# A change to a kernel

A Trainium2 kernel in raw Bass. Each change is traced through the code before it is run; then its result is given, and at the end why.

## The inputs

From the reference program:

~~~python
kernel_name = 'mk_conv_attn_hybrid_d4_conv_nchw256_r4_ad93f4'
~~~

The reference program's inputs, by name, type and shape:

~~~text
x: float32 [8, 64, 16, 16]
L0_conv_w_qkv: float32 [192, 64, 1, 1]
L0_conv_w_dw: float32 [192, 1, 5, 5]
L0_conv_w_pw: float32 [192, 8, 1, 1]
L0_conv_w_proj: float32 [64, 128, 1, 1]
L0_conv_bn_gamma: float32 [64]
L0_conv_bn_beta: float32 [64]
L0_conv_bn_mean: float32 [64]
L0_conv_bn_var: float32 [64]
L1_conv_weight: float32 [64, 64, 3, 3]
L2_attn_Wcq: float32 [64, 24]
L2_attn_q_norm_w: float32 [24]
L2_attn_Wq_nope: float32 [24, 512]
L2_attn_Wq_rope: float32 [24, 256]
L2_attn_Wckv: float32 [64, 32]
L2_attn_kv_norm_w: float32 [32]
L2_attn_Wk_nope: float32 [32, 512]
L2_attn_Wv: float32 [32, 512]
L2_attn_Wk_rope: float32 [64, 16]
L2_attn_W_imp: float32 [64, 1]
L2_attn_Wsel_k: float32 [64, 768]
L2_attn_Wsel_v: float32 [64, 512]
L2_attn_Wwin_k: float32 [64, 768]
L2_attn_Wwin_v: float32 [64, 512]
L2_attn_Wgate: float32 [64, 3]
L2_attn_Wproj: float32 [512, 64]
L2_ffn_router_w: float32 [8, 64]
L2_ffn_w1: float32 [8, 64, 64]
L2_ffn_b1: float32 [8, 64]
L2_ffn_w2: float32 [8, 64, 64]
L2_ffn_b2: float32 [8, 64]
L3_attn_w_qkv: float32 [64, 384]
L3_attn_w_out: float32 [128, 64]
L3_attn_b_out: float32 [64]
L3_ffn_Wr: float32 [64, 8]
L3_ffn_br: float32 [8]
L3_ffn_W1: float32 [8, 64, 128]
L3_ffn_b1: float32 [8, 128]
L3_ffn_W2: float32 [8, 128, 64]
L3_ffn_b2: float32 [8, 64]
L3_ffn_gamma: float32 [64]
L3_ffn_beta: float32 [64]
~~~

## The kernel

This version passes the check below. Parts that the changes do not touch are left out, as marked.

~~~python
from contextlib import ExitStack
import numpy as np
import concourse.bass as bass
from concourse import mybir
ALU = mybir.AluOpType
ACT = mybir.ActivationFunctionType
AX = mybir.AxisListType
F32 = mybir.dt.float32
BF16 = mybir.dt.bfloat16
P = 128
B, C, H, W = 8, 64, 16, 16
T = H * W
NT = T // P
PITCH = 20
HEADS, NOPE, ROPE, VDIM = 16, 32, 16, 32
CQ, CKV = 24, 32
HD = NOPE + ROPE
KEEP, WINDOW = 128, 32
# ... lines 19 to 22 left out
HB = HEADS * BR
HALF = HEADS // 2
ROW = 64
# ... lines 26 to 34 left out
PREP = dict(dw_kv=26, dw_q=26, wi_kv=64, wi_q=64, pw_kv=128, pw_q=64, conv1=5 * 64,
            wkn_t=HEADS * CKV)
EARLY = dict(pairmean=128, w_q0=64, w_kv0=128, proj0=128, bn=4, blk8=128, ident=128)
LATE = dict(nw=1, w_v1=512, w_v=512, w_p=4 * 64,
# ... lines 39 to 41 left out
            w_small=68, w_kr=128, qtab=T, w_q=HEADS * 128, w_k=HEADS * 128)
FINAL = dict(f1=E * FF, fb1=E, f2=E * C, fb2=C, gamma=C, beta=C)
MASKS = dict(identb=128, causal_s=128, band_s=128, band_s1=BAND, causal_t=128, band_t=128, band_t0=BAND)
def offsets(table):
    at, out = 0, {}
    for name, n in table.items():
        out[name] = (at, n)
        at += n
    return out, at
def build(nc, x_in, prep_in, early_in, late_in, masks_in, final_in, y_out):
    ctx = ExitStack()
    with ctx:
        def sb(name, shape, dt=F32):
            return ctx.enter_context(nc.sbuf_tensor(name, shape, dt))
        sems = {}
        def S(name):
            if name not in sems:
                sems[name] = ctx.enter_context(nc.semaphore("s_" + name))
            return sems[name]
        eo, en = offsets(EARLY)
        lo, ln = offsets(LATE)
        mo, mn = offsets(MASKS)
        early = sb("early", [P, en])
        late_n = lo["w_small"][0]
        late = sb("late", [P, late_n])
# ... lines 67 to 70 left out
        kq = sb("kq", [P, HALF, WIDE])
        toks = sb("toks", [P, 7, HEADS, ROW])
# ... lines 73 to 75 left out
        def cst(name):
            for table, tile in ((eo, early), (lo, late), (mo, masks), (po, prep), (fo, final)):
# ... lines 78 to 86 left out
        ties = cst("ties").rearrange("p (t m) -> p t m", t=NT)
        first8 = cst("first8").rearrange("p (e j) -> p e j", e=E)
        conv1 = cst("conv1").rearrange("p (n m) -> p n m", n=len(PAIRS3))
        dw_kv, dw_q = cst("dw_kv"), cst("dw_q")
        wkn_t = cst("wkn_t").rearrange("p (h m) -> p h m", h=HEADS)
        w_v1, w_v = cst("w_v1"), cst("w_v")
        max_b = masks[:, P:P + 2 * P + BAND]
        score_b = masks[:, P + 2 * P + BAND:P + 4 * P + 2 * BAND]
# ... lines 95 to 100 stand in the diff
        ropes = sb("ropes", [P, NT, 2, HALF, 8])
        wc_kv = sb("wc_kv", [P, 13, P])
        wc_q = sb("wc_q", [P, 13, C])
        bin1 = sb("bin1", [P, 5, C])
        binn = sb("binn", [P, 5, C])
        bnc = sb("bnc", [P, 4])
        half = sb("half", [P, 1])
        onesk = sb("onesk", [P, BR, 32])
        meank = sb("meank", [P, P])
# ... lines 110 to 141 left out
        ta = sb("ta", [P, 2, NT, 2, HALF, 8])
        tb = sb("tb", [P, 2, NT, 2, HALF, 8])
        cnH = sb("cnH", [P, T])
        xnH = sb("xnH", [P, T])
        selH = sb("selH", [P, KEEP])
# ... lines 147 to 155 left out
        v1 = sb("v1", [P, NT, HEADS * VDIM])
        vw = sb("vw", [P, NT, HEADS * VDIM])
        vs = sb("vs", [P, HEADS * VDIM])
# ... lines 159 to 172 left out
        cmp_, cmq_ = keep5[:, 0:NT, :], keep5[:, NT:2 * NT, :]
        yb = sb("yb", [P, NT, E * C])
        ysum = sb("ysum", [P, NT, C])
        t3 = sb("t3", [P, NT, C])
        q3 = sb("q3", [P, T])
        srow = o0
        kv3, kvq = [yb[:, i, :].rearrange("p (t g d) -> p t g d", t=NT, d=16) for i in range(2)]
        yb = yb[:, :, :].rearrange("p t (e c) -> p t e c", e=E)
# ... lines 181 to 188 stand in the diff
        kqf = kq[:, :, :].rearrange("p k n -> p (k n)")
        toksf = toks[:, :, :, :].rearrange("p s h d -> p (s h d)")
        prf = pr[:, :, :, :].rearrange("p a b n -> p (a b n)")
        YE = 4 * T
        y4s = [(kqf if i < B - 1 else prf)[:, i % (B - 1) * YE:(i % (B - 1) + 1) * YE]
               .rearrange("p (g x t) -> p g x t", g=2, x=2) for i in range(B)]
        hfb = [toksf[:, fn + i * YE:fn + (i + 1) * YE].rearrange("p (e t) -> p e t", e=4) for i in range(4)]
        x4c = [toksf[:, fn + 4 * YE + i * T:fn + 4 * YE + (i + 1) * T] for i in range(2)]
        at = YE
        lr, rw, load, rt = [prf[:, at + i * E:at + i * E + (E if i < 3 else 12)] for i in range(4)]
        at += 5 * E
        r8, r8b, wdiag = [prf[:, at + i * E * E:at + (i + 1) * E * E].rearrange("p (a b) -> p a b", a=E)
                          for i in range(3)]
        at += 3 * E * E
        wpick = prf[:, at:at + B * E].rearrange("p (n e) -> p n e", e=4)
        wpart = prf[:, at + B * E:at + B * E + 2 * B]
        at += B * E + 2 * B
        wsel = prf[:, at:at + 2 * B * 32].rearrange("p (n c) -> p n c", c=32)
        eye = prf[:, at + 2 * B * 32:at + 2 * B * 32 + 32]
        own = prf[:, at + 2 * B * 32 + 32:at + 2 * B * 32 + 36]
# ... lines 209 to 216 left out
        def bank(name, banks=1):
            return ctx.enter_context(nc.psum_tensor(name, [P, 512] if banks == 1 else [P, banks, 512], F32))
        ring, heads = bank("ring", 2), bank("heads", 2)
        PV = bank("pv")
        wide = [ring[:, 0, :], ring[:, 1, :], heads[:, 0, :], heads[:, 1, :]]
        SA, SB_, SC = bank("side_a"), bank("side_b"), bank("side_c")
# ... lines 223 to 226 left out
        PAIRS = HEADS // 2
        PARTS = 2 * PAIRS
        VALUES = ("v1", "vs", "vw")
        PROJECTED = [(kind, half_) for half_ in range(2) for kind in ("q", "w", "k1", "s")]
        ROTATED = [(kind, half_) for half_ in range(2) for kind in ("q", "w", "s")]
        SLOT = dict(k1=0, w=2, s=4, q=5)
# ... lines 233 to 235 left out
        VALUE_AT = {2: "v1", 3: "vs", 4: "vw"}
        PROJECT_AT = {8 * half_ + 4 + i: (kind, half_) for half_ in range(2) for i, kind in
                      enumerate(("q", "w", "k1", "s"))}
# ... lines 239 to 255 left out
        ORDER = ('filled', 'scored', 'early', 'maxed', 'late', 'turned', 'weighed')
# ... lines 257 to 285 left out
        def each(units, t):
            return [(n, unit) for n in range(B) for unit in units(n, t)]
# ... lines 288 to 312 left out
        def run(name, fronts, backs, restart=None, ahead=None, **hooks):
            for t in TIMES:
                if restart is not None and t % ROUNDS == 0:
                    restart()
                for part in ORDER:
                    if part in hooks:
                        hooks[part](t)
                        continue
                    for n in range(B if part in ("early", "late") else 0):
                        if 2 * (t - FRONT_AT[n]) + (part == "late") in FRONT_SLOTS[name]:
                            next(fronts[n], None)
                        if 2 * (t - REST_AT[n]) + (part == "late") in BACK_SLOTS[name]:
                            next(backs[n], None)
                    if ahead is not None and part in ("early", "late"):
                        forward(name, ahead, 2 * (t - REST_AT[-1]) + (part == "late"))
        def hidden_of(u, j):
            return (heads, ring)[u % 2][:, j % 2, j // 2 * T:(j // 2 + 1) * T]
        def y4_bank(u):
            return (SB_, SC)[u % 2] if u < BEFORE_OUT else PV
# ... lines 332 to 334 left out
        def _(sp):
            sp.dma_start(prep, prep_in).then_inc(S("prep"), 16)
            sp.dma_start(early[:, :], early_in).then_inc(S("early"), 16)
            for half_ in range(2):
                sp.dma_start(xin[half_ * C:(half_ + 1) * C, :], x_in[0]).then_inc(S("x_loaded"), 16)
            a = lo["qtab"][0]
            sp.dma_start(qtab, late_in[:, a:a + T]).then_inc(S("turned_tables"), 16)
            sp.dma_start(late[:, :], late_in[:, 0:late_n]).then_inc(S("late"), 16)
            a = lo["w_small"][0]
            sp.dma_start(w_sm[:, 0:68], late_in[:, a:a + 68]).then_inc(S("small_weights"), 16)
# ... lines 345 to 361 stand in the diff
                    sp.dma_start(final[0:C, :], final_in[0:C, :]).then_inc(S("final"), 16)
                    sp.dma_start(final[C:P, 0:E * FF], final_in[0:C, 0:E * FF]).then_inc(S("final"), 16)
                    sp.dma_start(final[C:P, E * FF:fn], final_in[C:P, E * FF:fn]).then_inc(S("final"), 16)
                    a = fo["fb2"][0]
                    for j in range(4):
                        for g in range(2):
                            sp.dma_start(fb4[32 * j:32 * j + 32, g, :],
                                         final_in[4 * g + j:4 * g + j + 1, a:a + C].rearrange("o (x c) -> c (o x)", x=2),
                                         allow_slow_non_contiguous=True)\
                                .then_inc(S("final"), 16)
                for n in range(B - 1):
                    if t == FRONT_AT[n] + 3:
                        sp.wait_ge(S("x_free"), n + 1)
                        for half_ in range(2):
                            sp.dma_start(xin[half_ * C:(half_ + 1) * C, :], x_in[n + 1])\
                                .then_inc(S("x_loaded"), 16)
                for n, g in each(sums, t):
                    sp.wait_ge(S("inverted"), n * 4 + g + 1)
                    sp.dma_start(scale_out, rden[:, :]).then_inc(S("scale_stored"), 16)
                    sp.wait_ge(S("scale_stored"), n * 64 + 16 * g + 16)
                    for j in range(4):
                        sp.dma_start(scale[32 * j:32 * j + 32, :, :], scale_out[32 * j:32 * j + BR, :].unsqueeze(0)
                                     .broadcast_to((32, BR, T))).then_inc(S("scale_loaded"), 16)
            for b in range(B):
                sp.wait_ge(S("y_copied"), b + 1)
                sp.dma_start(y_out[b], yc[b % 2]).then_inc(S(f"y_stored{b % 2}"), 16)
            for parity in range(2):
                sp.wait_ge(S(f"y_stored{parity}"), 16 * (B // 2))
        @block.gpsimd
        def _(pool):
# ... lines 392 to 431 left out
            def add_branches(of, g):
                pool.wait_ge(S("branch_out"), of * 12 + 3 * g + 3)
                if g == 0 and of > 0:
                    pool.wait_ge(S("attn_out"), of)
                nc.gpsimd.tensor_tensor(oT[:, g, :], ob[:, g % 2, 0, :], ob[:, g % 2, 1, :], ALU.add)\
                    .then_inc(S("pool_add"), 1)
                pool.wait_ge(S("pool_add"), of * 4 + g + 1)
# ... lines 439 to 444 left out
            def rope_k1(n):
# ... lines 446 to 448 left out
                for d in range(2):
                    a = nc.gpsimd.tensor_tensor(
                        toks[:, 0:2, :, NOPE + 8 * d:NOPE + 8 * d + 8],
                        ka[:, :, d, :].unsqueeze(2).broadcast_to((P, NT, HEADS, 8)),
                        kb[:, :, 1 - d, :].unsqueeze(2).broadcast_to((P, NT, HEADS, 8)), ALU.add)
                a.then_inc(S("k1_roped"), 1)
            def filled(t):
# ... lines 456 to 458 left out
                for n, (kind, k) in each(fills, t):
                    if kind == "V" or PROJECTED[k] not in ROTATED:
                        continue
                    i = ROTATED.index(PROJECTED[k])
                    name, half_ = PROJECTED[k]
                    tokens = 1 if name == "s" else NT
                    at = SLOT[name]
                    pool.wait_ge(S("rope_parts"), n * len(ROTATED) + i + 1)
                    for d in range(2):
                        a = nc.gpsimd.tensor_tensor(
                            toks[:, at:at + tokens, half_ * HALF:half_ * HALF + HALF, NOPE + 8 * d:NOPE + 8 * d + 8],
                            ta[:, i % 2, 0:tokens, d, :, :], tb[:, i % 2, 0:tokens, 1 - d, :, :], ALU.add)
# ... lines 471 to 479 left out
        def _(pe):
# ... lines 481 to 487 left out
            for i in range(13):
                m = pe.matmul((SA, SB_)[i // 8][:, (i % 8) * C:(i % 8 + 1) * C],
# ... lines 490 to 495 left out
            def transpose_tok(src, dst, col, done):
                pe.sem_inc(S("pe_gap"), 1)
                for t in range(NT):
                    m = pe.transpose(dst[0:C, col + t * P:col + (t + 1) * P], src[:, t, :], ident)
                m.then_inc(S(done), 1)
            def front(n, mean_bank=SA):
# ... lines 502 to 551 left out
                pe.sem_inc(S("pe_gap"), 1)
# ... lines 553 to 568 left out
                for t in range(NT):
                    pe.matmul(SA[:, 172:172 + BR], meank[:, :], sm[:, t, 64:64 + BR], start=(t == 0),
# ... lines 571 to 582 left out
                pe.matmul(SA[:, 1:2], meank[:, :], gs[:, 7:8], start=False, stop=True)\
# ... lines 584 to 590 left out
            def back(n, image):
# ... lines 592 to 595 left out
                for t in range(NT):
                    for g in range(4):
                        m = pe.matmul(SC[:, t * C:(t + 1) * C], oT[:, g, t * P:(t + 1) * P], w_p[:, g, :],
# ... lines 599 to 602 left out
                transpose_tok(xp, SB_, 0, "xn2_turned")
                yield
                after(n, "xnT2")
                for t in range(NT):
                    m = pe.matmul(SB_[:, t * E:(t + 1) * E], xpT[:, t * P:(t + 1) * P], cst("r2"),
                                  start=True, stop=True)
                m.then_inc(S("logits"), 1)
                for i in range(2):
                    m = pe.matmul(SC[:, i * T:(i + 1) * T], w1[:, i, :], xpT[:, :], start=True, stop=True)
# ... lines 612 to 614 left out
                for i in range(2):
                    m = pe.matmul(SB_[:, i * T:(i + 1) * T], w1[:, 2 + i, :], xpT[:, :], start=True, stop=True)
# ... lines 617 to 619 left out
                for t in range(NT):
                    for i in range(4):
                        m = pe.matmul((SC, SB_)[t][:, i * P:(i + 1) * P], hm[:, i, t * P:(t + 1) * P], w2[:, i, :],
# ... lines 623 to 626 left out
                transpose_tok(xp, SB_, 0, "xn3_turned")
                yield
                after(n, "xnT3")
                pe.matmul(SC[:, 0:T], cst("q3"), xpT[:, :], start=True, stop=True).then_inc(S("q3_out"), 1)
                for t in range(NT):
                    m = pe.matmul(SB_[:, t * T:(t + 1) * T], xpT[:, t * P:(t + 1) * P], cst("kv3"),
# ... lines 633 to 637 left out
                for t in range(NT):
                    m = pe.matmul(SC[:, 0:P], kvf[:, t, P:2 * P], kvf[:, t, 0:P], start=(t == 0),
# ... lines 640 to 642 left out
                after(n, "dots_masked")
                pe.matmul(SC[:, P:P + C], dT[:, :], cst("out3"), start=True, stop=True).then_inc(S("dots_out"), 1)
                yield
                after(n, "m3")
                for t in range(NT):
                    m = pe.matmul(SB_[:, t * C:(t + 1) * C], q3[:, t * P:(t + 1) * P], m3[:, :],
                                  start=True, stop=True)
                m.then_inc(S("attn3"), 1)
# ... lines 651 to 657 stand in the diff
            next(first_front)
            pe.wait_ge(S("late"), 16)
            pe.wait_ge(S("convolution"), 1)
            for h in range(HEADS):
                m = pe.matmul(heads[32:64, 0, h * NOPE:(h + 1) * NOPE], wkn_t[0:NOPE, h, :], ident[0:NOPE, 0:NOPE],
                              start=True, stop=True)
            pe.wait_ge(S("turned_tables"), 16)
            for t in range(NT):
                m = pe.transpose(heads[:, 1, t * P:(t + 1) * P], qtab[:, t * P:(t + 1) * P], ident)
# ... lines 667 to 673 stand in the diff
                    pe.wait_ge(S("exp_done"), n * PARTS + k + 1)
                if kind == "T":
                    pe.wait_ge(S("turned"), n * PAIRS + k + 1)
                if kind == "F":
                    pe.wait_ge(S("q_kept"), n * PAIRS + k + 1)
                if kind == "V":
                    pe.wait_ge(S("v_kept"), n * 3 + k + 1)
                if kind in ("A", "B"):
                    pe.wait_ge(S("maxima"), n * PARTS + 2 * k + (kind == "B") + 1)
                if kind == "H":
                    pe.wait_ge(S("nope_kept"), n * len(PROJECTED) + k + 1)
# ... lines 685 to 714 stand in the diff
                    pe.wait_ge(S("nope_kept"), of * len(PROJECTED) + k + 4)
                    pe.wait_ge(S("roped"), of * len(ROTATED) + k // 4 * 3 + 3)
                    pe.wait_ge(S("k1_roped"), of + 1)
                for slot_ in range(7):
                    m = pe.transpose(ring[:, slot_ // 4, slot_ % 4 * P:(slot_ % 4 + 1) * P],
                                     toks[:, slot_, 2 * k:2 * k + 2, :].rearrange("p h d -> p (h d)"), ident)
                m.then_inc(S("turn"), 1)
            def turn_query(k, of):
                pe.wait_ge(S("maxima"), of * PARTS + 2 * k + 2)
# ... lines 724 to 728 left out
            def max_scores(kind, k, of):
                if kind == "A":
                    pe.wait_ge(S("turned_bf16"), of * PAIRS + k + 1)
                    pieces = [(2 * P, 0, KS, P), (3 * P, 1, KS, P), (0, 1, K1, 2 * P)]
                else:
                    for j in range(2):
                        pe.matmul(heads[:, j, 0:2 * P + BAND], identb, max_b, start=True, stop=False)
                    pieces = [(0, 0, K1, P), (P, 0, KW, P), (2 * P, 1, KW + T - BAND, BAND)]
                for at, qt, key0, keys in pieces:
                    for j in range(2):
                        rows = slice(ROW * j, ROW * j + HD)
                        m = pe.matmul(heads[:, j, at:at + keys], kqb[rows, k % 2, Q + qt * P:Q + (qt + 1) * P],
                                      kqb[rows, k % 2, key0:key0 + keys], start=kind == "A",
                                      stop=at >= 2 * P)
                if kind == "A":
                    for j in range(2):
                        m = pe.matmul(heads[:, j, P:2 * P], identb, max_b[:, 0:P], start=False, stop=True)
                m.then_inc(S("max_scores"), 1)
            def scores(image, r):
# ... lines 748 to 755 left out
                for at, key0, q_, nq in pieces:
                    for j in range(2):
                        rows = slice(ROW * j, ROW * j + ROW)
                        m = pe.matmul(ring[:, j, at:at + nq], kq[rows, k, key0:key0 + P],
                                      kq[rows, k, Q + q_:Q + q_ + nq], start=r % 2 == 0, stop=at > P)
# ... lines 761 to 767 left out
            def denominators(of, g):
                pe.wait_ge(S("exp_done"), of * PARTS + 4 * (g + 1))
                if g or of:
                    pe.wait_ge(S("branch_out"), of * 12 + 3 * g)
# ... lines 772 to 778 left out
            def weigh(of, u):
                g, br = u // 3, u % 3
                if br == 0:
                    pe.wait_ge(S("inverted"), of * 4 + g + 1)
                    if g == 0:
                        pe.wait_ge(S("v_kept"), of * 3 + 3)
                else:
                    pe.wait_ge(S("branch_out"), of * 12 + u)
                pieces = {0: [(v1, 0, 0, T, 0, 0), (v1, 1, P, T, 1, 0)], 1: [(vs, None, 0, T, 0, T)],
                          2: [(vw, 1, P, T, 1, P), (vw, 0, P, BAND, 1, 3 * P), (vw, 0, 0, P, 1, 2 * P)]}[br]
                for i, (vals, t, q_, end, part, a) in enumerate(pieces):
                    for j in range(4):
                        cols = slice((4 * g + j) * VDIM, (4 * g + j + 1) * VDIM)
                        m = pe.matmul(PV[32 * j:32 * j + 32, q_:end], vals[:, cols] if t is None else vals[:, t, cols],
# ... lines 793 to 819 left out
            def turn_in(image):
# ... lines 821 to 825 left out
                pe.sem_inc(S("pe_gap"), 1)
# ... lines 827 to 829 left out
            def hidden(u):
# ... lines 831 to 834 left out
                elif u == 1:
                    pe.wait_ge(S("exp_done"), B * PARTS)
                else:
                    pe.wait_ge(S("f_gelu"), u - 1)
                for j in range(4):
                    rows = slice(j % 2 * C, j % 2 * C + C)
                    m = pe.matmul(hidden_of(u, j), f1[rows, u % 2 * 4 + j, :], x4c[u // 2 % 2][rows, :], start=True,
                                  stop=True)
                m.then_inc(S("f_hidden"), 1)
# ... lines 844 to 850 stand in the diff
                if u >= 2:
                    pe.wait_ge(S("y4_kept"), u - 1 if u < BEFORE_OUT else u)
                for x in range(2):
                    for j in range(4):
                        m = pe.matmul(y4_bank(u)[32 * j:32 * j + 32, x * T:(x + 1) * T],
                                      f2[:, u % 2 * 4 + j, 32 * x:32 * x + 32], hfb[u % 4][:, j, :], start=True, stop=True)
                m.then_inc(S("y4_out"), 1)
            def ahead_of_route():
# ... lines 859 to 866 left out
            pe.matmul(SC[0:B, 0:E], xbar[:, :], cst("r3"), start=True, stop=True).then_inc(S("route_logits"), 1)
            forward("PE", ahead, 33)
            pe.wait_ge(S("route1"), 1)
            pe.matmul(SC[0:B, 16:16 + E], meank[0:B, 0:B], rw[0:B, :], start=True, stop=True)\
# ... lines 871 to 873 left out
            pe.matmul(SC[:, P:P + B * E], meank[:, :], wdiag[:, :, :].rearrange("p b e -> p (b e)"),
                      start=True, stop=True).then_inc(S("route_bc"), 1)
            forward("PE", ahead, 35)
            def combine(b):
# ... lines 878 to 883 left out
                for t in range(NT):
                    for x in range(2):
                        for g in range(2):
                            m = pe.matmul((SB_, SA)[b % 2][:, t * C + 32 * x:t * C + 32 * x + 32],
# ... lines 888 to 890 left out
            def turn_out(b):
# ... lines 892 to 894 left out
                pe.sem_inc(S("pe_gap"), 1)
                for t in range(NT):
                    m = pe.transpose(SC[0:C, t * P:(t + 1) * P], tf[b % 2][:, t, :], ident)
# ... lines 898 to 905 left out
        def _(act):
# ... lines 907 to 909 left out
            def front(n, image):
                kv_tok = lambda src, at, c: src[:, at:at + T].rearrange("p (t c) -> p t c", t=NT)[:, :, c:c + C]
                after(n, "kv1_turned")
                act.activation(ktok[:, :, C:P], kv_tok(SA, 0, 0), ACT.Relu)
                act.activation(vtok[:, :, C:P], kv_tok(SA, 0, C), ACT.Copy)
                act.activation(ktok[:, :, 0:C], kv_tok(SA, T, 0), ACT.Relu)
                act.activation(vtok[:, :, 0:C], kv_tok(SA, T, C), ACT.Copy).then_inc(S("kv_ready"), 1)
                yield
                if image:
                    act.wait_ge(S("handed"), image * 3)
                after(n, "xn1_turned")
                act.activation(xnT[0:C, :], SA[0:C, 0:T], ACT.Copy).then_inc(S("xnT1"), 1)
                yield
                after(n, "cn_turned")
                act.activation(cnT[0:C, :], SA[0:C, T:2 * T], ACT.Copy, scale=cst("nw")[0:C, :])\
# ... lines 925 to 929 left out
                act.activation(selT[C:P, :], SA[C:P, 0:P], ACT.Copy).then_inc(S("selT"), 1)
                yield
            def back(n, image):
                after(n, "xn2_turned")
                act.activation(xpT[0:C, :], SB_[0:C, 0:T], ACT.Copy).then_inc(S("xnT2"), 1)
                yield
                after(n, "logit_max")
                for t in range(NT):
                    act.activation(pe8[:, t, :], SB_[:, t * E:(t + 1) * E], ACT.Exp, bias=c8[:, t, 1:2],
                                   accum_out=c8[:, t, 2:3]).then_inc(S("logit_exp"), 1)
                yield
                for u in range(2):
                    act.wait_ge(S("hidden"), image * 2 + u + 1)
                    for i in range(2):
                        a = act.activation(hm[:, 2 * u + i, :], (SC, SB_)[u][:, i * T:(i + 1) * T], ACT.Gelu,
# ... lines 945 to 948 left out
                act.activation(xpT[0:C, :], SB_[0:C, 0:T], ACT.Copy).then_inc(S("xnT3"), 1)
                yield
                after(n, "q3_out")
                act.activation(q3[:, :], SC[:, 0:T], ACT.Copy).then_inc(S("q3_copied"), 1)
                yield
                after(n, "token_mean")
                slot = slice(image, image + 1)
                act.activation(xbar[0:C, slot], SC[0:C, 0:1], ACT.Copy).then_inc(S("xbar_kept"), 1)
                act.wait_ge(S("xbar_kept"), n)
                act.sem_inc(S("sc_free"), 1)
# ... lines 959 to 972 left out
            def filled(t):
                for n, (kind, k) in each(fills, t):
                    if kind == "V":
                        values(n, k)
                    else:
                        projected(n, k)
                handed(t)
            def values(n, i):
                unit = VALUES[i]
                act.wait_ge(S("values"), n * 3 + i + 1)
# ... lines 983 to 989 stand in the diff
            def projected(n, i):
# ... lines 991 to 998 stand in the diff
                    if kind == "T":
                        act.wait_ge(S("turn"), n * PAIRS + k + 1)
                        flat = ring[:, :, :].rearrange("p b n -> p (b n)")
                        act.activation(kq[:, k, :], flat[:, 0:WIDE], ACT.Copy).then_inc(S("turned"), 1)
                        act.wait_ge(S("turned"), n * PAIRS + k + 1)
                        if n or k >= 2:
                            act.wait_ge(S("max_scores"), n * PARTS + 2 * k - 2)
                        act.activation(kqb[:, k % 2, :], kq[:, k, :], ACT.Copy).then_inc(S("turned_bf16"), 1)
                    else:
                        act.wait_ge(S("turn_q"), n * PAIRS + k + 1)
                        act.wait_ge(S("turned_bf16"), n * PAIRS + k + 1)
                        act.activation(kq[:, k, Q:Q + T], ring[:, 0, 0:T], ACT.Copy).then_inc(S("q_kept"), 1)
            def handed(t):
                for n in range(B):
                    for src, dst, rows, name, at in HANDED:
                        if t == HEADS_AT[n] + at + 1:
# ... lines 1015 to 1021 stand in the diff
            def keep_x4(image):
                act.wait_ge(S("x4_turned"), image + 1)
                if image >= 2:
                    act.wait_ge(S("f_hidden"), 2 * image - 2)
                act.activation(x4c[image % 2][:, :], SA[:, 0:T], ACT.Copy)\
                    .then_inc(S("x4c"), 1)
            def gelu(u):
# ... lines 1029 to 1031 left out
                for j in range(4):
                    at = u % 2 * 4 + j
                    a = act.activation(hfb[u % 4][:, j, :], hidden_of(u, j), ACT.Gelu, bias=cst("fb1")[:, at:at + 1])
# ... lines 1035 to 1041 left out
            def ahead_of_route():
                act.wait_ge(S("final"), FINALS)
                for kind, i in AHEAD:
                    if kind == "Y" and i < BY_DVE:
                        continue
# ... lines 1047 to 1053 left out
            for k, (src, dst, sums_) in enumerate(((lr, rw, rt[0:B, 2:3]), (rw, lr, rt[0:B, 6:7]), (lr, rw, None))):
                act.wait_ge(S("route_max"), k + 1)
                act.activation(dst[0:B, :], src[0:B, :], ACT.Exp, bias=rt[0:B, 4 * k + 1:4 * k + 2],
                               **({} if sums_ is None else {"accum_out": sums_})).then_inc(S("route_exp"), 1)
                forward("ACT", ahead, 33 + k)
            for b in range(B + 2):
                forward("ACT", ahead, 36 + b)
                if there(b - 2):
# ... lines 1062 to 1064 left out
                    act.activation(yc[b % 2], SC[0:C, 0:T], ACT.Copy).then_inc(S("y_copied"), 1)
        @block.vector
        def _(dve):
            V = nc.vector
            count = [0]
            def link(ins):
                count[0] += 1
                ins.then_inc(S("dve_chain"), 1)
                dve.wait_ge(S("dve_chain"), count[0])
# ... lines 1074 to 1076 left out
            for tile in (img[0], img[1], xnT, xpT, cnT, selT, cnH, xnH, selH, cn,
                         w_kn, xbar, gs):
# ... lines 1079 to 1083 left out
            V.memset(meank[:, :], 1.0 / T)
# ... lines 1085 to 1104 left out
            def tok(src):
                return src[:, 0:NT * C].rearrange("p (t c) -> p t c", t=NT)
# ... lines 1107 to 1112 left out
            def group_var(n, src, which):
                after(n, f"gn{which}_mean")
                link(V.tensor_copy(gm[:, :], src[:, 0:2]))
# ... lines 1116 to 1119 left out
            def group_apply(n, x, which):
                after(n, f"gn{which}_rstd")
                xv = x[:, :].rearrange("p (h w) -> p h w", h=H)
                for i in range(2):
                    for up in range(2):
                        dy, dx = (2, 2) if not up else (2, 1) if i == 0 else (1, 2)
                        r = slice(C * up, C * up + C)
# ... lines 1127 to 1148 left out
            def front(n, image, mean_bank=SA):
# ... lines 1150 to 1159 left out
                for rows in range(2):
                    for up in range(2):
                        a = V.tensor_scalar(q0[C * rows:C * rows + C, up * P:up * P + P],
                                            SA[C * up:C * up + C, T + (1 - rows) * P:2 * T - rows * P], 0.0, None,
# ... lines 1164 to 1189 left out
                link(V.tensor_copy(t1n[:, :, :], tok(SA)))
                layer_stats(t1n, st, mv, 1)
                link(V.tensor_copy(all_t4[:, image, :, :], t1n[:, :, :]))
# ... lines 1193 to 1197 left out
                dve.sem_inc(S("small_copied"), 1)
# ... lines 1199 to 1212 left out
                dve.sem_inc(S("score_read"), 1)
# ... lines 1214 to 1252 left out
            def back(n, image):
                after(n, "attn_out")
                link(V.tensor_tensor(t2[:, :, :], tok(SC), all_t4[:, image, :, :], ALU.add))
# ... lines 1256 to 1260 left out
                link(V.tensor_reduce(c8[:, :, 0], SB_[:, 0:NT * E].rearrange("p (t e) -> p t e", t=NT),
# ... lines 1262 to 1286 left out
                for t in range(NT):
                    dve.wait_ge(S("expert_out"), image * 2 + t + 1)
                    V.tensor_tensor(yb[:, t, :, :].rearrange("p e c -> p (e c)"), (SC, SB_)[t][:, :], cst("b2"),
# ... lines 1290 to 1296 left out
                link(V.tensor_tensor(t3[:, :, :], t2[:, :, :], ysum[:, :, :], ALU.add))
                layer_stats(t3, st2, mv2, 3)
                yield
                layer_apply(n, t3, mv2, gv2, xp, 3)
                yield
                after(n, "kv3_out")
                kvp = SB_[:, :].rearrange("p (g d) -> p g d", d=16)
# ... lines 1304 to 1314 left out
                link(V.tensor_tensor(t3[:, :, :], t3[:, :, :], cst("bout").unsqueeze(1).broadcast_to((P, NT, C)),
                                     ALU.add))
                yield
                after(n, "n3_rstd")
                V.tensor_tensor(kk, k3, bc(2), ALU.mult).then_inc(S("kv3_normed"), 1)
                yield
                after(n, "dots")
                V.tensor_tensor(dT[:, :], SC[:, 0:P], cst("blk16"), ALU.mult).then_inc(S("dots_masked"), 1)
                yield
                after(n, "dots_out")
# ... lines 1325 to 1339 stand in the diff
                next(first_front)
            dve.wait_ge(S("composed"), 1)
            for i, src in enumerate(wide):
                k = min(4, 13 - 4 * i)
                V.tensor_copy(wc_kv[:, 4 * i:4 * i + k, :], src[:, 0:k * P].rearrange("p (n m) -> p n m", n=k))
            V.tensor_copy(wc_q[:, 0:8, :], SA[:, :].rearrange("p (n m) -> p n m", n=8))
            link(V.tensor_copy(wc_q[:, 8:13, :], SB_[:, 0:5 * C].rearrange("p (n m) -> p n m", n=5)))
            dve.sem_inc(S("convolution"), 1)
            dve.wait_ge(S("late"), 16)
# ... lines 1349 to 1355 stand in the diff
                a = V.tensor_copy(ropes[:, :, x, :, :], turned_tab[:, :, 104 - 8 * x:112 - 8 * x].unsqueeze(2)
                                  .broadcast_to((P, NT, HALF, 8)))
            link(a)
            dve.sem_inc(S("tables_kept"), 1)
            dve.wait_ge(S("masks"), 16)
            link(V.tensor_copy(masks[:, :], masks32))
            dve.sem_inc(S("prepared"), 1)
            def filled(t):
                for n, (kind, k) in each(fills, t):
                    if kind == "V" or PROJECTED[k] not in ROTATED:
                        continue
                    i = ROTATED.index(PROJECTED[k])
                    tokens = 1 if PROJECTED[k][0] == "s" else NT
# ... lines 1369 to 1371 left out
                    src = heads[:, 1, 0:tokens * P]
                    V.tensor_tensor(ta[:, i % 2, 0:tokens, :, :, :].rearrange("p t x h d -> p t (x h) d"),
                                    src.rearrange("p (t n d) -> p t n d", t=tokens, d=8),
                                    ropec[:, 0:tokens, :].unsqueeze(2).broadcast_to((P, tokens, HEADS, 8)), ALU.mult)
                    V.tensor_tensor(tb[:, i % 2, 0:tokens, :, :, :].rearrange("p t x h d -> p (t x h d)"), src,
                                    ropes[:, 0:tokens, :, :, :].rearrange("p t x h d -> p (t x h d)"), ALU.mult)\
                        .then_inc(S("rope_parts"), 1)
            def maxed(t):
                for n, (kind, k) in each(maxima_of, t):
                    dve.wait_ge(S("max_scores"), n * PARTS + 2 * k + (kind == "B") + 1)
                    q_ = toks[:, SLOT["q"]:SLOT["q"] + 2, 2 * k:2 * k + 2, :]
                    if kind == "A":
                        V.tensor_reduce(q_[:, 1, :, HD], heads[:, :, 0:2 * P], AX.X, ALU.max)
                        V.tensor_reduce(q_[:, :, :, HD + 1].rearrange("p t h -> p h t"),
                                        heads[:, :, 2 * P:4 * P].rearrange("p h (t n) -> p h t n", t=2), AX.X, ALU.max)\
                            .then_inc(S("maxima"), 1)
                    else:
                        V.tensor_reduce(q_[:, 0, :, HD:HD + 3:2],
                                        heads[:, :, 0:2 * P].rearrange("p h (r n) -> p h r n", r=2), AX.X, ALU.max)
                        V.tensor_reduce(q_[:, 1, :, HD + 2], heads[:, :, 2 * P:2 * P + BAND], AX.X, ALU.max)\
                            .then_inc(S("maxima"), 1)
            def invert(of, g):
                dve.wait_ge(S("den_sum"), of * 4 + g + 1)
                if g or of:
                    dve.wait_ge(S("scale_stored"), of * 64 + 16 * g)
                V.reciprocal(rden[:, :], PV[:, T:2 * T]).then_inc(S("inverted"), 1)
            def branch(of, u):
                g, br = u // 3, u % 3
                dve.wait_ge(S("weighed"), of * 12 + u + 1)
                if br == 0:
                    dve.wait_ge(S("scale_loaded"), of * 256 + 64 * g + 64)
                    if g >= 2 or of:
                        dve.wait_ge(S("o_summed"), of * 4 + g - 1)
                V.scalar_tensor_tensor(out=ob[:, g % 2, br, :], in0=PV[:, 0:T], scalar=all_gates[:, of, br:br + 1],
# ... lines 1406 to 1408 left out
                for n, g in each(sums, t):
                    invert(n, g)
                for n, u in each(weighs, t):
                    branch(n, u)
            def add_beta(images):
                link(V.tensor_tensor(all_t4[:, images, :, :].rearrange("p b t c -> p (b t) c"),
                                     all_t4[:, images, :, :].rearrange("p b t c -> p (b t) c"),
# ... lines 1416 to 1421 stand in the diff
                    dve.wait_ge(S("x4_turned"), image - 1)
                V.tensor_copy(x4s[image % 2][:, :, :].rearrange("p t (i c) -> p t i c", i=2),
                              all_x4[:, image, :, :].unsqueeze(2).broadcast_to((P, NT, 2, C)))\
                    .then_inc(S("x4_fetched"), 1)
            def keep_y4(u):
                dve.wait_ge(S("y4_out"), u + 1)
                V.tensor_tensor(y4s[u // 2][:, u % 2, :, :], y4_bank(u)[:, :].rearrange("p (x t) -> p x t", x=2),
                                fb4[:, u % 2, :].unsqueeze(2).broadcast_to((P, 2, T)), ALU.add)\
                    .then_inc(S("y4_kept"), 1)
            def ahead_of_route():
# ... lines 1432 to 1440 left out
                add_beta(slice(0, B - 1))
# ... lines 1442 to 1451 left out
            add_beta(slice(B - 1, B))
            R = slice(0, B)
            dve.wait_ge(S("route_logits"), 1)
            link(V.tensor_tensor(lr[R, :], SC[R, 0:E], cst("br3")[R, :], ALU.add))
# ... lines 1456 to 1463 left out
            link(V.tensor_scalar(load[R, :], SC[R, 16:16 + E], float(T) * T, None, ALU.mult))
# ... lines 1465 to 1493 left out
            link(V.tensor_tensor(wpick, SC[:, P:P + B * E].rearrange("p (n e) -> p n e", e=4),
                                 own.unsqueeze(1).broadcast_to((P, 2 * B, 4)), ALU.mult))
            link(V.tensor_reduce(wpart, wpick, AX.X, ALU.add))
            for images in (slice(0, 2), slice(2, B)):
                n = slice(2 * images.start, 2 * images.stop)
# ... lines 1499 to 1501 left out
            def take(b):
                dve.wait_ge(S("f_out"), b + 1)
                st5, mv5, _ = stats5[b % 2]
                ins = V.tensor_tensor(yf[b % 2], tok((SB_, SA)[b % 2]),
                                      all_x4[:, b, :, :], ALU.add)
                link(ins)
                dve.sem_inc(S("ln5_in"), 1)
# ... lines 1509 to 1515 left out
            def finish(b):
# ... lines 1517 to 1525 left out
                for i in range(NT):
                    a = V.scalar_tensor_tensor(out=tf[b % 2][:, i, :], in0=yg[b % 2][:, i, :], scalar=gv5[:, i:i + 1],
                                               in1=all_t4[:, b, i, :], op0=ALU.mult, op1=ALU.add)
# ... lines 1529 to 1568 left out
def _pack(table, parts):
    out = np.zeros((P, sum(table.values())), np.float32)
    at = 0
    for name, n in table.items():
        a = np.asarray(parts[name])
        out[:a.shape[0], at:at + n] = a.reshape(a.shape[0], n)
        at += n
# ... lines 1576 to 1579 left out
def _lay_out(x):
# ... lines 1581 to 1589 left out
        two = second_tap(pair, 5)
# ... lines 1591 to 1607 left out
        two = second_tap(pair, 3)
# ... lines 1609 to 1620 left out
    qn = x["L2_attn_Wq_nope"].reshape(CQ, HEADS, NOPE)
    kn = x["L2_attn_Wk_nope"].reshape(CKV, HEADS, NOPE)
    p["wqn_t"], p["wkn_t"] = qn.transpose(2, 1, 0), kn.transpose(2, 1, 0)
    qr = x["L2_attn_Wq_rope"].reshape(CQ, HEADS, ROPE)
    p["w_q"] = np.concatenate([qn, z(CQ, HEADS, 32), qr, qr, _swap(qr), _swap(qr)], 2)
    wv1 = z(64, 512)
    wv1[32:64] = x["L2_attn_Wv"]
    p["w_v1"], p["w_v"] = wv1, np.concatenate([x["L2_attn_Wwin_v"], x["L2_attn_Wsel_v"]])
    k = np.concatenate([x["L2_attn_Wwin_k"], x["L2_attn_Wsel_k"]]).reshape(P, HEADS, HD)
    r = k[:, :, NOPE:]
    p["w_k"] = np.concatenate([k[:, :, :NOPE], z(P, HEADS, 32), r, _swap(r), r, _swap(r)], 2)
# ... lines 1632 to 1651 left out
    return {
# ... lines 1653 to 1655 left out
        "late": _pack(LATE, p),
# ... lines 1657 to 1671 left out
~~~

## The check

Each version is built for the chip and then run in the instruction-level simulator with its race detector on. The run must end, and the outputs must be finite and agree with the reference within bounds. A version can fail by a data race, a semaphore race, a deadlock, NaN or inf, wrong values, a read of memory that it has not written, or a refusal by the build. The simulator fills memory that was never written with NaN and refuses most reads of bytes that still belong to an earlier tile. The race detector takes semaphore waits and drains, with what follows from them, as order. Queue order serves between TensorE's matmuls and transposes, except in the row-tile case below; on another engine it does not order a compute instruction's write after an earlier compute instruction's read, whatever the distance. It also counts as data races, when nothing orders them, two engines on one PSUM bank and 32-partition quadrant, reads included; two matmuls from different row tiles of one tiling mode into one bank and quadrant; and two Pool instructions in which different Q7 cores both read or both write the same 16 partitions, the cores being counted from each operand's start partition. A wait on an engine's compute instruction covers its earlier compute instructions. Most reads of SBUF or PSUM bytes last written under another tensor's name are refused, padding included.

## Change 1, to the kernel above

~~~diff
--- before.py
+++ after.py
@@ -95,6 +95,8 @@
         w_sm = sb("w_sm", [P, 84])
         w_cn = sb("w_cn", [P, 2, HALF * HD])
         w_k = sb("w_k", [P, 2, HALF * HD])
+        w_s = sb("w_s", [P, 2, HALF * NOPE])
+        w_vs = sb("w_vs", [P, HEADS * VDIM // 2])
         w_kn = sb("w_kn", [P, HEADS * NOPE])
         qtab = kq[:, :, :].rearrange("p k n -> p (k n)")[:, mn:mn + T]
         ropec = sb("ropec", [P, NT, 8])
@@ -181,8 +183,6 @@
         n3 = sb("n3", [P, 4, NT * 16])
         dT = sb("dT", [P, P])
         m3 = sb("m3", [P, C])
-        t4 = sb("t4", [P, NT, C])
-        x4 = sb("x4", [P, NT, C])
         all_t4 = sb("all_t4", [P, B, NT, C])
         all_x4 = sb("all_x4", [P, B, NT, C])
         xbar = sb("xbar", [P, B])
@@ -345,17 +345,34 @@
             a = lo["w_kr"][0] + 64
             sp.dma_start(w_sm[:, 68:84], late_in[:, a:a + ROPE]).then_inc(S("small_weights"), 16)
             sp.dma_start(masks32, masks_in).then_inc(S("masks"), 16)
-            for out, rows, name in ((w_cn, P, "w_q"), (w_k, P, "w_k")):
+            for out, name in ((w_cn, "w_q"), (w_k, "w_k")):
                 a = lo[name][0]
-                heads_in = late_in[0:rows, a:a + HEADS * 128].rearrange("p (h m) -> p h m", m=128)
-                for half_ in range(2):
-                    of = slice(half_ * HALF, half_ * HALF + HALF)
-                    sp.dma_start(out[0:rows, half_, 0:HALF * NOPE].rearrange("p (h d) -> p h d", d=NOPE),
-                                 heads_in[:, of, 0:NOPE]).then_inc(S("head_weights"), 16)
-                    for x in range(2):
-                        at = HALF * (NOPE + 8 * x)
-                        sp.dma_start(out[0:rows, half_, at:at + 8 * HALF].rearrange("p (h d) -> p h d", d=8),
-                                     heads_in[:, of, 64 + 8 * x:72 + 8 * x]).then_inc(S("head_weights"), 16)
+                heads_in = late_in[0:C, a:a + HEADS * 128].rearrange("p (h m) -> p h m", m=128)
+                for rows in (slice(0, C), slice(C, P)):
+                    for half_ in range(2):
+                        of = slice(half_ * HALF, half_ * HALF + HALF)
+                        sp.dma_start(out[rows, half_, 0:HALF * NOPE].rearrange("p (h d) -> p h d", d=NOPE),
+                                     heads_in[:, of, 0:NOPE]).then_inc(S("head_weights"), 16)
+                        for x in range(2):
+                            at = HALF * (NOPE + 8 * x)
+                            sp.dma_start(out[rows, half_, at:at + 8 * HALF].rearrange("p (h d) -> p h d", d=8),
+                                         heads_in[:, of, 64 + 8 * x:72 + 8 * x]).then_inc(S("head_weights"), 16)
+            a = lo["w_k"][0]
+            sel_in = late_in[C:P, a:a + HEADS * 128].rearrange("p (h m) -> p h m", m=128)
+            for half_ in range(2):
+                of = slice(half_ * HALF, half_ * HALF + HALF)
+                sp.dma_start(w_s[0:C, half_, :].rearrange("p (h d) -> p h d", d=NOPE), sel_in[:, of, 0:NOPE])\
+                    .then_inc(S("head_weights"), 16)
+                for x in range(2):
+                    sp.dma_start(w_s[C:P, half_, 8 * HALF * x:8 * HALF * (x + 1)].rearrange("p (h d) -> p h d", d=8),
+                                 sel_in[:, of, 64 + 8 * x:72 + 8 * x]).then_inc(S("head_weights"), 16)
+            sp.wait_ge(S("late"), 16)
+            a, v = lo["w_v1"][0], lo["w_v"][0]
+            sp.dma_start(late[96:P, a:a + HEADS * VDIM], late_in[32:C, a:a + HEADS * VDIM]).then_inc(S("value_weights"), 16)
+            sp.dma_start(late[C:P, v:v + HEADS * VDIM], late_in[0:C, v:v + HEADS * VDIM]).then_inc(S("value_weights"), 16)
+            for x in range(2):
+                sp.dma_start(w_vs[C * x:C * x + C, :], late_in[C:P, v + T * x:v + T * x + T])\
+                    .then_inc(S("value_weights"), 16)
             for t in TIMES:
                 if t == REST_AT[-1] - 5:
                     sp.wait_ge(S("turn_q"), B * PAIRS)
@@ -651,7 +668,7 @@
                 yield
                 after(n, "xn4")
                 for t in range(NT):
-                    m = pe.matmul(SC[0:C, 0:1], x4[:, t, :], meank[:, 0:1], start=(t == 0), stop=(t == NT - 1))
+                    m = pe.matmul(SC[0:C, 0:1], all_x4[:, image, t, :], meank[:, 0:1], start=(t == 0), stop=(t == NT - 1))
                 m.then_inc(S("token_mean"), 1)
                 yield
             first_front = front(1, SC)
@@ -667,7 +684,8 @@
             m.then_inc(S("tables"), 1)
             pe.wait_ge(S("tables_kept"), 1)
             pe.wait_ge(S("tok_set"), 3)
-            pe.wait_ge(S("head_weights"), 16 * 12)
+            pe.wait_ge(S("head_weights"), 16 * 30)
+            pe.wait_ge(S("value_weights"), 16 * 4)
             def free(users, user):
                 kind, n, k = user_before(users, user)
                 if kind == "S":
@@ -685,30 +703,39 @@
                     if PROJECTED[k] in ROTATED:
                         pe.wait_ge(S("rope_parts"), n * len(ROTATED) + ROTATED.index(PROJECTED[k]) + 1)
             def values(unit):
-                if unit == "vs":
-                    m = pe.matmul(heads[:, 0, :], selH[:, :], w_v[:, :], start=True, stop=True)
-                for t in range(NT if unit != "vs" else 0):
-                    cols = slice(t * P, (t + 1) * P)
-                    if unit == "v1":
-                        m = pe.matmul(heads[:, t, :], cnH[:, cols], w_v1[:, :],
-                                      start=True, stop=True)
-                    else:
-                        m = pe.matmul(heads[:, t, :], xnH[:, cols], w_v[:, :], start=True, stop=True)
+                for t in range(NT):
+                    if unit == "vs":
+                        rows = slice(C * t, C * t + C)
+                        m = pe.matmul(heads[:, t, 0:T], selH[rows, :], w_vs[rows, :], start=True, stop=True)
+                        continue
+                    rows = slice(C * t + 32, C * t + C) if unit == "v1" else slice(C * t, C * t + C)
+                    src, w = (cnH, w_v1) if unit == "v1" else (xnH, w_v)
+                    m = pe.matmul(heads[:, t, :], src[rows, t * P:(t + 1) * P], w[rows, :], start=True, stop=True)
                 m.then_inc(S("values"), 1)
             def projected(unit, n):
                 kind, half_ = unit
                 if half_ == 0 and kind != "k1":
                     pe.wait_ge(S("handed"), n * 3 + ("q", "s", "w").index(kind) + 1)
-                src, w = {"q": (cnH, w_cn), "w": (xnH, w_k), "k1": (cnH, w_kn), "s": (selH, w_k)}[kind]
-                for t in range(1 if kind == "s" else NT):
-                    tokens = src[:, t * P:(t + 1) * P]
-                    if kind == "k1":
-                        m = pe.matmul(heads[:, 0, t * T:(t + 1) * T], tokens, w[:, half_ * T:(half_ + 1) * T],
+                if kind == "s":
+                    pe.matmul(heads[:, 0, 0:T], selH[0:C, :], w_s[0:C, half_, :], start=True, stop=True)
+                    m = pe.matmul(heads[:, 1, 0:P], selH[C:P, :], w_s[C:P, half_, 0:P], start=True, stop=True)
+                elif kind == "k1":
+                    for t in range(NT):
+                        rows = slice(C * t + 32, C * t + C)
+                        m = pe.matmul(heads[:, t, 0:T], cnH[rows, t * P:(t + 1) * P], w_kn[rows, half_ * T:(half_ + 1) * T],
                                       start=True, stop=True)
-                        continue
-                    pe.matmul(heads[:, 0, t * T:(t + 1) * T], tokens, w[:, half_, 0:T], start=True, stop=True)
-                    m = pe.matmul(heads[:, 1, t * P:(t + 1) * P], tokens, w[:, half_, T:T + P],
-                                  start=True, stop=True)
+                else:
+                    src, w, depth = (cnH, w_cn, 32) if kind == "q" else (xnH, w_k, C)
+                    for first in range(2):
+                        for t in range(NT):
+                            rows = slice(C * t, C * t + depth)
+                            tokens = src[rows, t * P:(t + 1) * P]
+                            if t == first:
+                                m = pe.matmul(heads[:, 0, t * T:(t + 1) * T], tokens, w[rows, half_, 0:T], start=True,
+                                              stop=True)
+                            else:
+                                m = pe.matmul(heads[:, 1, t * P:(t + 1) * P], tokens, w[rows, half_, T:T + P], start=True,
+                                              stop=True)
                 m.then_inc(S("projected"), 1)
             def turn_pair(k, of):
                 if k % 4 == 0:
@@ -844,7 +871,7 @@
             def expert_out(u):
                 pe.wait_ge(S("f_gelu"), u + 1)
                 if u == 0:
-                    pe.wait_ge(S("x4_kept"), B - 1)
+                    pe.wait_ge(S("xn4"), B - 1)
                     pe.wait_ge(S("sc_free"), B)
                 if u == BEFORE_OUT:
                     pe.wait_ge(S("branch_out"), B * 12)
@@ -983,7 +1010,7 @@
                 if n:
                     act.wait_ge(S("weighed"), n * 12 - 2 + i)
                 if unit == "vs":
-                    a = act.activation(vs[:, :], heads[:, 0, :], ACT.Copy)
+                    a = act.activation(vs[:, :].rearrange("p (x n) -> p x n", x=2), heads[:, :, 0:T], ACT.Copy)
                 else:
                     a = act.activation((v1 if unit == "v1" else vw)[:, :, :], heads[:, :, :], ACT.Copy)
                 a.then_inc(S("v_kept"), 1)
@@ -991,8 +1018,9 @@
                 kind, half_ = PROJECTED[i]
                 act.wait_ge(S("projected"), n * len(PROJECTED) + i + 1)
                 tokens = 1 if kind == "s" else NT
+                nope = heads[:, :, 0:T] if kind == "k1" else heads[:, 0, 0:tokens * T].rearrange("p (t n) -> p t n", t=tokens)
                 act.activation(toks[:, SLOT[kind]:SLOT[kind] + tokens, half_ * HALF:(half_ + 1) * HALF, 0:NOPE],
-                               heads[:, 0, 0:tokens * T].rearrange("p (t h d) -> p t h d", t=tokens, d=NOPE),
+                               nope.rearrange("p t (h d) -> p t h d", d=NOPE),
                                ACT.Copy).then_inc(S("nope_kept"), 1)
             def turned(t):
                 for n, (kind, k) in each(turns, t):
@@ -1015,7 +1043,8 @@
                             after(n + 1, name)
                             if n:
                                 act.wait_ge(S("values"), n * 3 - 3 + at)
-                            act.activation(dst[rows, :], src[rows, :], ACT.Copy).then_inc(S("handed"), 1)
+                            act.activation(dst[0:C, :], src[rows, :], ACT.Copy)
+                            act.activation(dst[C:P, :], src[rows, :], ACT.Copy).then_inc(S("handed"), 1)
             HANDED = ((cnT, cnH, slice(0, C), "cnT", 1), (selT, selH, slice(C, P), "selT", 2),
                       (xnT, xnH, slice(0, C), "xnT1", 3))
             act.sem_inc(S("sc_free"), 1)
@@ -1325,15 +1354,11 @@
                 V.tensor_copy(m3[:, :], SC[:, P:P + C]).then_inc(S("m3"), 1)
                 yield
                 after(n, "attn3")
-                link(V.tensor_tensor(t4[:, :, :], tok(SB_), t3[:, :, :], ALU.add))
+                t4, x4 = all_t4[:, image, :, :], all_x4[:, image, :, :]
+                link(V.tensor_tensor(t4, tok(SB_), t3[:, :, :], ALU.add))
                 layer_stats(t4, st2, mv2, 4)
                 yield
                 layer_apply(n, t4, mv2, gv2, x4, 4)
-                V.tensor_copy(all_t4[:, image, :, :], t4[:, :, :])
-                yield
-                dve.wait_ge(S("xn4"), n)
-                link(V.tensor_copy(all_x4[:, image, :, :], x4[:, :, :]))
-                dve.sem_inc(S("x4_kept"), 1)
                 yield
             first_front = front(1, 0, SC)
             for _ in range(3):
@@ -1349,7 +1374,8 @@
             dve.wait_ge(S("small_weights"), 32)
             link(V.tensor_scalar(w_sm[:, 68:84], w_sm[:, 68:84], 1.0 / HEADS, None, ALU.mult))
             dve.wait_ge(S("tables"), 1)
-            V.tensor_copy(w_kn[32:64, :], heads[32:64, 0, :])
+            for half_ in range(2):
+                V.tensor_copy(w_kn[C * half_ + 32:C * half_ + C, :], heads[32:C, 0, :])
             turned_tab = heads[:, 1, 0:T].rearrange("p (t n) -> p t n", t=NT)
             V.tensor_copy(ropec[:, :, :], turned_tab[:, :, 64:72])
             for x in range(2):
@@ -1416,6 +1442,7 @@
                                      cst("beta").unsqueeze(1).broadcast_to((P, (images.stop - images.start) * NT, C)),
                                      ALU.add))
             def fetch(image):
+                dve.wait_ge(S("xn4"), image + 1)
                 if image == 1:
                     dve.wait_ge(S("sel_x"), B)
                 if image >= 2:
~~~

### Trace

1. Hunks in order.
- Allocations: adds `w_s` [P,2,256] and `w_vs` [P,256]; drops `t4` and `x4`.
- SP loads: `w_cn` and `w_k` are filled on rows 0:64 and again on 64:128. `w_s` is filled from the select rows. `late` rows 96:128 and 64:128 are overwritten, and `w_vs` is filled, under new semaphore `value_weights`.
- PE `back`: `token_mean` reads `all_x4[:, image, t, :]`.
- PE waits: `head_weights` 480, `value_weights` 64.
- PE `values` and `projected`: operands sit on row halves; outputs go to `heads` banks 0 and 1.
- `expert_out` waits on `xn4` in place of `x4_kept`.
- ACT: `vs` and k1 nope copies read both banks; `handed` writes both halves.
- DVE `back` writes `all_t4` and `all_x4` directly, with one yield fewer. `w_kn` is copied to two row groups. `fetch` waits `xn4`.

2. Allocation. The additions are 2048 + 1024 bytes per partition, and the removals are 2·128·4 = 1024. Growth is 2 KiB, and the total cannot be formed from the printed lines.

3. Load counts. For `w_cn` and `w_k`: 2 tensors × 2 row sets × 2 halves × (1+2) = 24. For `w_s`: 2 × (1+2) = 6. Together 30, which matches `16 * 30`. The `value_weights` DMAs number 1+1+2 = 4, which matches `16 * 4`. Both waits ask for the full total, so no partial count can satisfy them.

4. Do the late overwrites race with the load of `late`? `sp.wait_ge(S("late"), 16)` stands before them. Regions: `w_v1` rows 96:128, `w_v` rows 64:128, disjoint columns. PE reads them only after `value_weights`. Source contents: `wv1[32:64]` holds Wv, so rows 32:64 copied to 96:128 is right. `w_v` has window rows 0:64 and select rows 64:128. The window half is duplicated in SBUF, while `w_vs` takes the select half from DRAM `late_in[C:P, v + T*x ...]`, which is untouched. Values agree.

5. `w_s` contents. `sel_in` is rows 64:128 of `w_k`. Nope goes to rows 0:64, 256 columns. Rope goes to rows 64:128, columns 0:64 and 64:128. PE reads `w_s[0:C, half_, :]` and `w_s[C:P, half_, 0:P]`; the unwritten columns 128:256 of the upper rows are never read.

6. Handed copies. For "selT" the source rows are 64:128, written to `selH[0:C]` and `selH[C:P]`. The increment sits on the second ACTIVATE, and a wait on it covers the earlier one. Per unit there is still one `handed`, so `n * 3 + ...` keeps its meaning. Reuse is guarded by `values` at n*3-3+at. That the `projected` readers of the previous image precede it depends partly on omitted tables; the values unit follows on the PE queue as before.

7. `w_kn`. Rows 32:64 and 96:128 both receive `heads[32:C, 0, :]`, 32 partitions each starting at 32 and 96. The k1 matmul uses `slice(C*t+32, C*t+C)`: t=0 gives 32:64, t=1 gives 96:128. Operand starts agree.

8. PSUM placement in `values`. Each half of the rows is a separate row tile. For v1: t=0 rows 32:64 to bank 0, t=1 rows 96:128 to bank 1. For vw: rows 0:64 to bank 0, rows 64:128 to bank 1. For vs: likewise, 256 columns in each. One row tile per bank, so no clash inside a unit. ACT reads `heads[:, :, 0:T]` as [P,2,256], matching `vs` as (x n).

9. PSUM placement in `projected`, kinds "s" and "k1". "s": rows 0:64 to bank 0, rows 64:128 to bank 1. "k1": t picks both row group and bank. These also stay separate, and the ACT reader uses `heads[:, :, 0:T]` for k1.

10. Kinds "q" and "w". Does the `first` loop keep one row tile per bank? By hand for "q", half_ 0, depth 32:
- M1, first=0, t=0: rows 0:32, t == first, so bank 0 columns 0:256.
- M2, first=0, t=1: rows 64:96, t != first, so bank 1 columns 128:256.
- M3, first=1, t=0: rows 0:32, t != first, so bank 1 columns 0:128.
- M4, first=1, t=1: rows 64:96, t == first, so bank 0 columns 256:512.
M2 and M3 are adjacent, come from row tiles 64 and 0, and both write bank 1 across all four quadrants. M1 and M4 do the same in bank 0. "w" repeats it with rows 0:64 and 64:128.

11. Is there an order between M2 and M3? No wait or increment stands inside the loop; `then_inc(S("projected"), 1)` is only on the last `m`. Queue order holds between TensorE's matmuls and transposes except between different row tiles of one tiling mode that write one bank and quadrant, and M2 to M3 is exactly that case. The Trainium skill's PSUM page says that two TensorE writes from different row tiles of one tiling mode into one bank and quadrant raise a collision, and that software must synchronise them. Disjoint columns do not help, since the hazard is per bank and quadrant. M1 and M3 share a row tile, as do M2 and M4, but neither chain links M2 to M3 or M1 to M4. M1 being longer than M2 is timing, not order.

12. Did the old code have this? There `tokens = src[:, ...]` used all 128 rows, one full tile, so sharing banks was ordered by the queue. Printed neighbours such as `max_scores` tie `rows = slice(ROW * j, ...)` to bank `j`. The new q/w loop breaks that tie.

13. Remaining places. `x4_kept` has no printed waiter left: `expert_out` now waits `xn4` at B-1. Its increment sits in the omitted `layer_apply`, already waited on through `after(n, "xn4")`. `fetch` waits image+1, which is reachable after each `back`. DVE writing `all_x4[:, image]` touches a fresh slice per image, so PE's `token_mean` of an earlier image is not overwritten. The dropped yield shifts nothing into error since `next(backs[n], None)` tolerates exhaustion; the slot tables are left out. The DVE chain orders `t4` through `link`.

14. Weighing. Loads, counts, contents and handovers hold as printed. The one finding is the row-tile crossing in banks 0 and 1 of `heads` for "q" and "w". It occurs at the first projected unit of image 0, on every schedule, with no semaphore between. The likely result is a reported data race on PSUM; an SBUF space refusal cannot be excluded but growth is only 2 KiB.

Verdict before the run: it fails with a data race (chance of passing: 12 in 100).

### Result

The version failed with a data race.

~~~text
PsumBankConflict: PSUM bank conflict (core 0): PE WRITE(heads) and the earlier PE WRITE(heads) both use PSUM bank 3, partitions 0-31, and nothing orders them: the earlier instruction is PE instruction #168 and engine PE is only synchronized with PE instructions through #164. PSUM collision: two Tensor Engine matmuls from different row tiles (stationary operands at SBUF partitions 64 and 0, tiling mode 32x128) write the same PSUM bank quadrant (partitions 0-127 and 0-127) without ordering. The PE array runs different row tiles of one tiling mode concurrently; on trn2 this is NRT error 1004 (PSUM_COLLISION) at 4 or more fp32 columns per matmul and silently wrong sums at 1-2 columns.
Prior Instruction I-1075 :  PE Matmult out=[dt.float32@heads_set+640:[[1024, 128], [1, 128]]] in=[dt.float32@w_cn_set+49408:[[768, 32], [1, 128]], dt.float32@cnH_set+16512:[[256, 32], [1, 128]]] start_tensor_calc=True stop_tensor_calc=True tile_size=(32, 128) tile_position=(64, 0) 
Current Instruction I-1076 :  PE Matmult out=[dt.float32@heads_set+512:[[1024, 128], [1, 128]]] in=[dt.float32@w_cn_set+256:[[768, 32], [1, 128]], dt.float32@cnH_set:[[256, 32], [1, 128]]] start_tensor_calc=True stop_tensor_calc=True tile_size=(32, 128) tile_position=(0, 0) 
~~~

## Trying a fix

Step 10 found it, with step 11's missing order: instruction I-1075, at `heads_set+640` and tile position (64, 0), is M2; I-1076, at `heads_set+512` and (0, 0), is M3. A repair can make PE wait for M2 before the second `first` round; that wait covers M1 too, ordering M4.

~~~diff
--- before.py
+++ after.py
@@ -728,4 +728,7 @@
                     src, w, depth = (cnH, w_cn, 32) if kind == "q" else (xnH, w_k, C)
                     for first in range(2):
+                        if first:
+                            m.then_inc(S("row_tiles"), 1)
+                            pe.wait_ge(S("row_tiles"), n * 4 + 2 * half_ + (kind == "w") + 1)
                         for t in range(NT):
                             rows = slice(C * t, C * t + depth)
~~~

Each round keeps one row tile per bank, and the wait on M2 separates the rounds in both banks. The count is q and w over two halves, four per image in the order of `PROJECTED`; each next increment follows the previous wait. Bank layout and readers stay as they were. Risks are one more semaphore against the limit, and a second fault in the changed `x4` handover or left-out schedule that this early stop hid. Chance of passing: 73 in 100.

The patched version passed the check.

The pass confirms that a wait between the two rounds is enough in the simulator; the patched version was not run on a chip. It cures the fault. `row_tiles` counts 1 to 4 per image, as the order of `PROJECTED` requires. It keeps the change's split operands and the pairing of row tiles inside a round. No other printed place shows the same slip.

## Why change 1 failed

The rule is on the Trainium skill's PSUM page: two different row tiles of one tiling mode must not write one bank and quadrant at the same time, and software must order such writes. Before the change every q and w operand covered all 128 rows, a single row tile, so queue order protected the shared banks.

A run on a chip is exposed to the fault: by that page such writes raise error 1004 at 4 or more fp32 columns, and these have at least 128.

The trace in hindsight. The verdict before the run was right, and steps 10 and 11 decided it. The recounts hold: 24 + 6 = 30 loads, 4 value loads, 2048 + 1024 - 1024 bytes of growth. The run settles step 14's doubt over an SBUF refusal, since the build went through. Step 6 on reuse of the handed tiles and step 13 on the increment of `xn4` in `layer_apply` rest on left-out lines; the patched version keeps both and met no fault there in the simulator.

To carry over. When a change splits full-height matmuls into row groups, list the row tile and PSUM bank of every matmul between two waits that cover the matmuls before them. Two different row tiles of one tiling mode on one bank and quadrant need an order between them, from a semaphore wait that covers the first or from a drain, even at disjoint columns.
